# A change to a kernel

A Trainium2 kernel in raw Bass. Each change is traced through the code before it is run; then its result is given, and at the end why.

## The inputs

The reference program's inputs, by name, type and shape:

~~~text
x: float32 [3125, 256]
src: int32 [50000]
dst: int32 [50000]
edge_type_8: int32 [50000]
L0_gnn_W1: float32 [8, 256, 256]
L0_gnn_Wroot1: float32 [256, 256]
L0_gnn_b1: float32 [256]
L0_gnn_W2: float32 [8, 256, 256]
L0_gnn_Wroot2: float32 [256, 256]
L0_gnn_b2: float32 [256]
L1_gnn_W: float32 [256, 64]
L1_gnn_Wl: float32 [4, 64]
L1_gnn_Wr: float32 [4, 64]
L1_gnn_b: float32 [64]
~~~

## The kernel

This version passes the check below. Parts that the changes do not touch are left out, as marked.

~~~python
from contextlib import ExitStack
import numpy as np
import concourse.bass as bass
from concourse import mybir
F32 = mybir.dt.float32
F16 = mybir.dt.float16
I32 = mybir.dt.int32
U8 = mybir.dt.uint8
ALU = mybir.AluOpType
ACT = mybir.ActivationFunctionType
PE = mybir.EngineType.PE
DVE = mybir.EngineType.DVE
P = 128
SHIFT = 7
def build_gnn(nc, x, src, dst, etype, W1, Wroot1, b1, W2, Wroot2, b2, Wg, Wl, Wr, bg, out):
    N, D = x.shape
    E = src.shape[0]
    R = W1.shape[0]
    OD, HEADS = Wg.shape[1], Wl.shape[0]
    TILES = -(-N // P)
    TAIL = N - (TILES - 1) * P
    KH = D // P
    EP = next(p for p in range(P, 0, -1) if E % p == 0)
    EC = E // EP
    CHUNKS = -(-(E // P + TILES) // 16) * 16
    GROUPS = CHUNKS // 4
    TURNS = GROUPS // 4
    PLAIN_TURNS = 2
    assert TILES % 5 == 0 and TILES == GROUPS // 4 - 1 and GROUPS % 8 == 0 and EC % 16 == 0
    assert CHUNKS >= EC and CHUNKS >= E // P + TILES and CHUNKS <= 512
    assert KH == 2 and HEADS * OD == D
    YC = R * D // 512
    BESIDE = {PLAIN_TURNS: ("hist", 2, 0), PLAIN_TURNS + 1: ("hist", 3, 2 * 5 * YC),
# ... lines 34 to 36 left out
    HC = TILES * R
    TW = OD + HEADS
    AW = D + HEADS
    EPS_LN, EPS_ROW, SLOPE = 1e-5, 1e-12, 0.2
    y_dram = nc.dram_tensor("y_rows", (TILES * P * R, D), F32, kind="Internal").ap()
    tab_dram = nc.dram_tensor("attention_rows", (TILES * P, TW), F32, kind="Internal").ap()
    y_tiles = y_dram.rearrange("(t p r) d -> p t (r d)", p=P, r=R)
    tab_tiles = tab_dram.rearrange("(t p) c -> p t c", p=P)
    with ExitStack() as ctx:
        def sb(name, shape, dt):
            return ctx.enter_context(nc.sbuf_tensor(name, shape, dt))
        def sem(name):
            return ctx.enter_context(nc.semaphore(name))
# ... lines 50 to 55 stand in the diff
        lane_no = sb("lane_no", [P, 1], F32)
        ident = sb("ident", [P, P], F32)
        ident16 = sb("ident16", [P, P], F16)
        before = sb("before", [P, P], F32)
        ones = sb("ones", [P, P], F32)
        zeros16 = sb("zeros16", [P, CHUNKS], F16)
        eps_col = sb("eps_col", [P, 1], F32)
        bias1 = sb("bias1", [P, D], F32)
        bias2 = sb("bias2", [P, D], F32)
        biasg = sb("biasg", [P, OD], F32)
        xb = sb("xb", [P, TILES * D], F32)
        acc = sb("acc", [P, TILES * AW], F32)
        feed = sb("feed", [P, 5, D], F32)
        hT = sb("hT", [P, 5, D], F32)
        w_sb = sb("w_sb", [P, KH, R * D], F32)
# ... lines 71 to 76 stand in the diff
        head_w = sb("head_w", [OD, OD + 2 * HEADS], F32)
        x1T = sb("x1T", [OD, 5, P], F32)
        tabst = sb("tabst", [P, TILES, TW], F32)
        el_tab = sb("el_tab", [P, TILES * HEADS], F32)
        src_i = sb("src_i", [EP, EC], I32)
        dst_i = sb("dst_i", [EP, EC], I32)
        et_i = sb("et_i", [EP, EC], I32)
        lists = sb("lists", [EP, 9, CHUNKS], F32)
        tmp_i, tmp2_i, low_i = (lists[:, k, :].bitcast(I32) for k in range(3))
        tile_f, pos, tile_rel = (lists[:, k, :] for k in range(3, 6))
        run = lists[:, 6:8, :]
        low16 = lists[:, 8, 0:CHUNKS // 2].bitcast(F16)
        n_in = sb("n_in", [EP, TILES], F32)
        tot_i = sb("tot_i", [P, TILES], I32)
        nch = sb("nch", [P, TILES], F32)
        cend = sb("cend", [P, TILES], F32)
        start = sb("start", [P, TILES], F32)
        tid_f = sb("tid_f", [1, CHUNKS], F32)
# ... lines 95 to 114 left out
        wide = cols[0:EP, 0:8 * CHUNKS].bitcast(F16).rearrange("p (s c) -> p s c", c=CHUNKS)
        lanes, lanes_hi, lanes_lo = (cols[0:EP, 8 * (CHUNKS + k * P):8 * (CHUNKS + (k + 1) * P)].bitcast(F16)
                                     .rearrange("p (b l u) -> p b l u", b=4, u=4) for k in range(3))
        for n, o in enumerate(orders):
            o.member = cols[0:EP, n * TILES * CHUNKS // 4:(n + 1) * TILES * CHUNKS // 4].bitcast(U8).rearrange(
                "p (k c) -> p k c", c=CHUNKS)
        arhs = cols[:, 0:16 * AW].rearrange("p (s c) -> p s c", c=AW)
        arows = cols[:, 16 * AW:16 * (AW + TW)].rearrange("p (s c) -> p s c", c=TW)
        rows = sb("rows", [P, 16, D], F32)
        ystage = rows[:, :, :].rearrange("p s d -> p (s d)").rearrange("p (n w) -> p n w", w=512)
        idx_ring = sb("idx_ring", [P, 32], I32)
        hot = sb("hot", [P, 16, P], F32)
        hots = sb("hots", [P, 16 * P], F32)
        hot16 = hots[:, 0:8 * P].bitcast(F16).rearrange("p (s n) -> p s n", n=P)
        hotT = hots[:, 8 * P:16 * P].rearrange("p (a n) -> p a n", a=2)
# ... lines 130 to 136 stand in the diff
        stats_done, sqrt_done = sem("stats_done"), sem("sqrt_done")
        normed = sem("normed")
        fed, turned, hT_done = sem("fed"), sem("turned"), sem("hT_done")
        y_prod = sem("y_prod")
        y_out = sem("y_out")
        y_stored = [sem(f"y_stored{n}") for n in range(YC)]
        root_prod, root_out = sem("root_prod"), sem("root_out")
        counts_ready = sem("counts_ready")
        counts_summed, counts_read = sem("counts_summed"), sem("counts_read")
        hist_ready, hist_used = sem("hist_ready"), sem("hist_used")
        rcnt_done = sem("rcnt_done")
        perm_lane, perm_ready = sem("perm_lane"), sem("perm_ready")
        perm_hi, perm_used = sem("perm_hi"), sem("perm_used")
        order_done = sem("order_done")
        idx_placed, pool_passed = sem("idx_placed"), sem("pool_passed")
        landed = [sem(f"landed{s}") for s in range(16)]
        hot_ready, turnT, hotT_done = sem("hot_ready"), sem("turnT"), sem("hotT_done")
        looked, picked, hot_w = sem("looked"), sem("picked"), sem("hot_w")
        summed1, added1 = sem("summed1"), sem("added1")
        hot2, summed2, added2 = sem("hot2"), sem("summed2"), sem("added2")
        x1_prod, x1_out, tab_prod, tab_out = sem("x1_prod"), sem("x1_out"), sem("tab_prod"), sem("tab_out")
        tab_stored = sem("tab_stored")
        hot3, turnT3, hotT3, looked3 = sem("hot3"), sem("turnT3"), sem("hotT3"), sem("looked3")
        z_sum, z_done, e_done, rhs_done = sem("z_sum"), sem("z_done"), sem("e_done"), sem("rhs_done")
        hot3_w, summed3, added3 = sem("hot3_w"), sem("summed3"), sem("added3")
        value_done, below, plus_done = sem("value_done"), sem("below"), sem("plus_done")
        exp_done, out_done, out_stored = sem("exp_done"), sem("out_done"), sem("out_stored")
        def at_least(eng, s, value):
            if not (isinstance(value, int) and value <= 0):
                eng.wait_ge(s, value)
        def turns(eng, step, lag, count=GROUPS, ring=4, peel=0):
            first = peel or (2 if lag >= 2 else 1)
            for i in range(first):
                for q in range(ring):
                    step(i, q)
            with eng.Fori(first, count // ring) as i:
                for q in range(ring):
                    step(i, q)
            for q in range(lag):
                step(count // ring, q)
        def item(i, q, lag, count=GROUPS, ring=4):
            i2, q2 = i + (q - lag) // ring, (q - lag) % ring
            there = not isinstance(i, int) or 0 <= ring * i2 + q2 < count
            return there, ring * i2 + q2, i2, q2
        def tile_ids(engine, o, g):
            _, ids = nc.values_load_multi_w_load_instructions(
                o.tid[0:1, bass.ds(4 * g, 4)], engines=[engine], min_val=0, max_val=TILES - 1,
                skip_runtime_bounds_check_because="the ids are clamped to TILES - 1 when they are made")
            return ids
        def node_tile(t, width=D):
            return bass.ds(t * width, width)
        def block_numbers(q, n, blocks, first):
            at = first + (q * YC + n) * blocks
            return range(at, at + blocks)
# ... lines 191 to 209 stand in the diff
            sp.dma_start(wg_sb[:, :, :], Wg.rearrange("(k p) e -> p k e", p=P)).then_inc(wg_in, 16)
            with nc.allow_non_contiguous_dma(reason="two 64 x 4 matrices, turned"):
                sp.dma_start(head_w[:, OD:OD + HEADS], Wr.rearrange("h o -> o h")).then_inc(wg_in, 16)
                sp.dma_start(head_w[:, OD + HEADS:], Wl.rearrange("h o -> o h")).then_inc(wg_in, 16)
            def store_y(layer):
                with sp.Fori(0, TILES) as t:
                    for n in range(YC):
                        sp.wait_ge(y_out, (t + layer * TILES) * YC + n + 1)
                        sp.dma_start(y_tiles[:, bass.ds(t, 1), n * 512:(n + 1) * 512],
                                     ystage[:, n:n + 1, :]).then_inc(y_stored[n], 16)
            store_y(0)
            sp.wait_ge(root_prod, TILES)
            load_weights(W2, Wroot2, w2_in)
            sp.wait_ge(added1, CHUNKS)
            store_y(1)
            for n in range(5):
                sp.wait_ge(tab_out, (n + 1) * TILES // 5)
                part = slice(n * TILES // 5, (n + 1) * TILES // 5)
                sp.dma_start(tab_tiles[:, part, :], tabst[:, part, :]).then_inc(tab_stored, 16)
            for t in range(0, TILES, 5):
                sp.wait_ge(out_done, t // 5 + 1)
                last = t + 5 >= TILES
                full = TILES - 1 - t if last else 5
                sp.dma_start(out[t * P:(t + full) * P, :].rearrange("(t p) d -> p t d", p=P),
                             xb[:, t * D:(t + full) * D].rearrange("p (t d) -> p t d", d=D)).then_inc(out_stored, 16)
                if last:
                    sp.dma_start(out[(TILES - 1) * P:, :], xb[0:TAIL, (TILES - 1) * D:]).then_inc(out_stored, 16)
            sp.wait_ge(out_stored, 16 * (-(-TILES // 5) + 1))
        @block.gpsimd
        def _(pool):
            pool.iota(iota16[:, :], [[1, 512]], base=0, channel_multiplier=0,
                      allow_small_or_imprecise_dtypes=True).then_inc(pool_const, 1)
            pool.iota(iota4[:, :, :], [[1, P], [0, 4]], base=0, channel_multiplier=0,
                      allow_small_or_imprecise_dtypes=True).then_inc(pool_const, 1)
            pool.iota(lane_no[:, :], [[1, 1]], base=0, channel_multiplier=1,
                      allow_small_or_imprecise_dtypes=True).then_inc(pool_const, 1)
# ... lines 246 to 253 stand in the diff
            def gather(layer, o, table, ring, used):
                def place(q, g):
                    pool.tensor_copy(idx_ring[:, 4 * q:4 * q + 4], o.idx[:, bass.ds(4 * g, 4)]).then_inc(idx_placed, 1)
                def step(i, q):
                    g = 8 * i + q
                    at_least(pool, used, g - 3)
                    pool.wait_ge(idx_placed, g + 1 + layer * (GROUPS + 1))
                    pool.sem_inc(pool_passed, 1)
                    for u in range(4):
                        if u == 2:
                            place((q + 1) % 8, g + 1)
                        s = 4 * (q % 4) + u
                        pool.indirect_dma_start(
                            out=ring[:, s, :], out_offset=None, in_=table,
                            in_offset=bass.IndirectOffsetOnAxis(ap=idx_ring[:, 4 * q + u:4 * q + u + 1], axis=0),
                        ).then_inc(landed[s], 16)
                place(0, 0)
                turns(pool, step, 0, GROUPS, 8)
            feed_tiles(0)
            pool.wait_ge(order_done, 1)
            for n in range(YC):
                pool.wait_ge(y_stored[n], 16 * TILES)
            gather(0, by_dst, y_dram, rows, summed1)
            pool.wait_ge(added1, CHUNKS)
            feed_tiles(1)
# ... lines 279 to 285 stand in the diff
            for n in range(5):
                pool.wait_ge(plus_done, n + 1)
                xs = xb[:, 5 * n * D:5 * (n + 1) * D]
                pool.tensor_tensor(xs, xs, expo[:, (n % 2) * 5 * D:(n % 2 + 1) * 5 * D], ALU.add).then_inc(out_done, 1)
        @block.tensor
        def _(pe):
            def turn_tile(i, q, phase):
                there, t, _, tq = item(i, q, 0, TILES, 5)
                if there:
                    pe.wait_ge(fed, t + 1 + phase * TILES)
                    at_least(pe, hT_done, t + phase * TILES)
                    for k in range(KH):
                        last = pe.transpose(turn_ps[:, k * P:(k + 1) * P], feed[:, tq, k * P:(k + 1) * P], ident[:, :])
                    last.then_inc(turned, 1)
            def product_tile(i, q, layer, beside=None):
                there, t, _, tq = item(i, q, 1, TILES, 5)
                if there:
                    pe.wait_ge(hT_done, t + 1 + layer * TILES)
                    for n in range(YC):
                        at_least(pe, y_out, (t + layer * TILES) * YC + n - 1)
                        for k in range(KH):
                            last = pe.matmul(bank[n % 2][:, :], hT[:, tq, k * P:(k + 1) * P],
                                             w_sb[:, k, n * 512:(n + 1) * 512], start=(k == 0), stop=(k == KH - 1))
                        last.then_inc(y_prod, 1)
# ... lines 310 to 312 left out
                    for k in range(KH):
                        last = pe.matmul(root_ps[:, 0:D], hT[:, tq, k * P:(k + 1) * P], wroot_sb[:, k, :],
                                         start=(k == 0), stop=(k == KH - 1))
                    last.then_inc(root_prod, 1)
            def histogram(c4, b):
                pe.wait_ge(hist_ready, c4 + 1)
                for u in range(4):
                    last = pe.matmul(hist_ps[:, 0:HC], lanes[:, b, :, u], wide[:, 4 * b + u, 0:HC],
                                     start=False, stop=False, skip_group_check=True)
                last.then_inc(hist_used, 1)
            def permute(c4, b):
                pe.wait_ge(perm_ready, c4 + 1)
                pe.wait_ge(perm_hi, c4 + 1)
                for u in range(4):
                    pe.matmul(perm_ps[0][:, 0:CHUNKS], lanes_hi[:, b, :, u], wide[:, 4 * b + u, :],
                              start=False, stop=False, skip_group_check=True)
                    last = pe.matmul(perm_ps[1][:, 0:CHUNKS], lanes_lo[:, b, :, u], wide[:, 4 * b + u, :],
                                     start=False, stop=False, skip_group_check=True)
                last.then_inc(perm_used, 1)
            def open_sum(ps, width):
                pe.matmul(ps[:, 0:width], zeros16[:, 0:P], zeros16[:, 0:width], start=True, stop=False,
                          skip_group_check=True)
            def sum_counts(n):
                pe.wait_ge(counts_ready, n + 1)
                at_least(pe, counts_read, n)
                pe.matmul(count_ps[:, 0:TILES], ones[0:EP, :], n_in[:, :], start=True, stop=True)
# ... lines 339 to 351 stand in the diff
            for i, (kind, blocks, first) in BESIDE.items():
                if first == 0:
                    if kind == "hist":
                        open_sum(hist_ps, HC)
# ... lines 356 to 358 left out
                def beside(q, n):
                    for c4 in block_numbers(q, n, blocks, first):
                        (histogram if kind == "hist" else permute)(c4, c4 % 4)
                for q in range(5):
                    turn_tile(i, q, 0)
                    product_tile(i, q, 0, lambda n: beside(q, n))
            layer1(TILES // 5, 0)
            with pe.Fori(PERM_BESIDE // 4, GROUPS // 4) as i:
# ... lines 367 to 370 left out
            def turn_hot(g, gq, ready, read_out, done):
                pe.wait_ge(ready, g + 1)
                at_least(pe, read_out, g - 1)
                for u in range(4):
                    last = pe.transpose(turn16[gq % 2][:, u * P:(u + 1) * P], hot16[:, 4 * gq + u, :], ident16[:, :])
                last.then_inc(done, 1)
            def look_up(g, gq, ids, table, width, ready, used, done):
                pe.wait_ge(ready, g + 1)
                at_least(pe, used, g - 1)
                for u in range(4):
                    last = pe.matmul(bank[4 + gq % 2][:, u * width:(u + 1) * width],
                                     hotT[:, gq % 2, u * P:(u + 1) * P], table[:, node_tile(ids[u], width)],
                                     start=True, stop=True)
                last.then_inc(done, 1)
            def sum_rows(g, gi, gq, layer, ready, added, done):
                pe.wait_ge(ready, g + 1)
                at_least(pe, added, 4 * (g - 1))
                for u in range(4):
                    s = 4 * gq + u
                    pe.wait_ge(landed[s], 16 * (gi + 1 + layer * TURNS))
                    last = pe.matmul(bank[2 * (gq % 2) + u // 2][:, (u % 2) * D:(u % 2 + 1) * D],
                                     hot[:, s, :], rows[:, s, :], start=True, stop=True)
                last.then_inc(done, 1)
            def step1(i, q):
                there, g, _, gq = item(i, q, 0)
                if there:
                    turn_hot(g, gq, hot_ready, hotT_done, turnT)
                there, g, _, gq = item(i, q, 1)
# ... lines 399 to 410 left out
            sum_counts(1)
            with pe.Fori(1, TILES // 5) as i:
# ... lines 413 to 417 left out
            def step2(i, q):
                there, g, gi, gq = item(i, q, 1)
                if there:
                    sum_rows(g, gi, gq, 1, hot2, added2, summed2)
                    permute(g + GROUPS, gq)
            turns(pe, step2, 1)
            pe.wait_ge(wg_in, 48)
            def table_rows(i, q):
                turn_tile(i, q, 2)
# ... lines 427 to 442 stand in the diff
            pe.wait_ge(order_done, 2)
            def step3(i, q):
                there, g, gi, gq = item(i, q, 4)
                if there:
                    pe.wait_ge(rhs_done, g + 1)
                    pe.wait_ge(hot3_w, g + 1)
                    for u in range(4):
                        s = 4 * gq + u
                        at_least(pe, added3, 4 * (g - 1) + u + 1)
                        last = pe.matmul(bank[u][:, 0:AW], hot[:, s, :], arhs[:, s, :], start=True, stop=True)
                        last.then_inc(summed3, 1)
                there, g, _, gq = item(i, q, 1)
                if there:
                    look_up(g, gq, tile_ids(PE, by_src, g), el_tab, HEADS, hotT3, z_done, looked3)
                there, g, _, gq = item(i, q, 0)
                if there:
                    turn_hot(g, gq, hot3, hotT3, turnT3)
# ... lines 460 to 468 stand in the diff
                    act.wait_ge(turned, t + 1 + phase * TILES)
                    if phase < 2:
                        at_least(act, root_prod, t - 4 + phase * TILES)
                    else:
                        at_least(act, x1_prod, t - 4)
                    act.activation(hT[:, tq, :], turn_ps[:, 0:D], ACT.Relu).then_inc(hT_done, 1)
            def pieces_out(i, q, layer, beside=None):
# ... lines 476 to 486 stand in the diff
                act.wait_ge(perm_lane, g + before_ + 1)
                for u in range(4):
                    last = act.activation(lanes_hi[:, b, :, u], lanes[:, b, :, u], ACT.Copy,
# ... lines 490 to 501 stand in the diff
            _, blocks, first = BESIDE[PLAIN_TURNS + 2]
            def beside(q, n):
                for c4 in block_numbers(q, n, blocks, first):
                    high_lanes(c4, c4 % 4, by_dst, 0)
            for q in range(5):
                turned_out(PLAIN_TURNS + 2, q, 0)
                pieces_out(PLAIN_TURNS + 2, q, 0, lambda n: beside(q, n))
            layer1(TILES // 5, 0)
            with act.Fori(PERM_BESIDE // 4, GROUPS // 4) as i:
                for b in range(4):
                    high_lanes(4 * i + b, b, by_dst, 0)
            def hot_turned(g, gq, turned_, used):
                act.wait_ge(turned_, g + 1)
                at_least(act, used, g - 1)
                return act.activation(hotT[:, gq % 2, :], turn16[gq % 2][:, 0:512], ACT.Copy)
            def step1(i, q):
                there, g, _, gq = item(i, q, 0)
                if there:
                    hot_turned(g, gq, turnT, looked).then_inc(hotT_done, 1)
                there, g, _, gq = item(i, q, 2)
                if there:
                    act.wait_ge(picked, g + 1)
                    at_least(act, summed1, g - 3)
                    for u in range(4):
                        last = act.activation(hot[:, 4 * gq + u, :], hot16[:, 4 * gq + u, :], ACT.Copy,
                                              scale=weight[:, bass.ds(4 * g + u, 1)])
                    last.then_inc(hot_w, 1)
            turns(act, step1, 2)
            def layer2(i, q):
                turned_out(i, q, 1)
# ... lines 532 to 546 stand in the diff
                    act.wait_ge(z_done, g + 1)
                    at_least(act, summed3, 4 * (g - 3))
                    act.activation(arhs[:, 4 * gq:4 * gq + 4, D:AW], zbuf[:, gq, :, :], ACT.Exp).then_inc(e_done, 1)
                    act.activation(hot[:, 4 * gq:4 * gq + 4, :], hot16[:, 4 * gq:4 * gq + 4, :],
                                   ACT.Copy).then_inc(hot3_w, 1)
                there, g, _, gq = item(i, q, 0)
                if there:
                    hot_turned(g, gq, turnT3, looked3).then_inc(hotT3, 1)
            turns(act, step3, 2)
            for n in range(5):
                act.wait_ge(value_done, n + 1)
                at_least(act, out_done, n - 1)
                e5 = expo[:, (n % 2) * 5 * D:(n % 2 + 1) * 5 * D].rearrange("p (t d) -> p t d", t=5)
                v5 = acc[:, :].rearrange("p (t c) -> p t c", c=AW)[:, 5 * n:5 * n + 5, 0:D]
# ... lines 561 to 564 left out
                act.activation(e5, e5, ACT.Copy, bias=-1.0).then_inc(exp_done, 1)
        @block.vector
        def _(dve):
            linked = [0]
            def link(ins):
# ... lines 570 to 589 stand in the diff
                                              op0=ALU.mult, op1=ALU.add))
                return tmp_i[:, real]
            def count(n, o, key, payload):
                link(dve.tensor_scalar(tmp_i[:, real], key, SHIFT, None, ALU.arith_shift_right))
                link(dve.tensor_copy(tile_f[:, real], tmp_i[:, real]))
                at_least(dve, counts_summed, n)
                for k in range(TILES):
                    dve.tensor_scalar(o.member[:, k, :], tile_f[:, :], float(k), None, ALU.is_equal, ALU.add,
                                      accum_out=n_in[:, k:k + 1])
                link(dve.drain())
                dve.nop().then_inc(counts_ready, 1)
                link(dve.tensor_scalar(low_i[:, real], key, P - 1, None, ALU.bitwise_and))
                if n == 0:
                    link(dve.tensor_copy(low16[:, real], low_i[:, real]))
                    link(dve.scalar_tensor_tensor(out=tile_rel[:, real], in0=tile_f[:, real], scalar=float(R),
                                                  in1=et_i[:, :], op0=ALU.mult, op1=ALU.add))
# ... lines 606 to 609 left out
                link(dve.scalar_tensor_tensor(out=pos[:, real], in0=tmp2_i[:, real], scalar=float(P),
                                              in1=low_i[:, real], op0=ALU.mult, op1=ALU.add))
                link(dve.tensor_scalar(o.lo[:, real], pos[:, real], 1.0, None, ALU.add))
            def place(n, o):
                dve.wait_ge(counts_summed, n + 1)
                link(dve.tensor_scalar(tot_i[:, :], count_ps[:, 0:TILES], float(P - 1), None, ALU.add))
                link(dve.tensor_scalar(tot_i[:, :], tot_i[:, :], SHIFT, None, ALU.arith_shift_right))
                link(dve.tensor_copy(nch[:, :], tot_i[:, :]))
                link(dve.tensor_tensor_scan(cend[:, :], nch[:, :], zeros16[:, 0:TILES], 0.0, ALU.add, ALU.add))
                link(dve.tensor_tensor(start[:, :], cend[:, :], nch[:, :], ALU.subtract))
                link(dve.scalar_tensor_tensor(out=start[:, :], in0=start[:, :], scalar=float(P),
                                              in1=count_ps[:, TILES:2 * TILES], op0=ALU.mult, op1=ALU.add))
                dve.nop().then_inc(counts_read, 1)
# ... lines 623 to 634 stand in the diff
                link(dve.tensor_copy(o.chunk[:, :], tmp2_i[:, :]))
                link(dve.tensor_scalar(tmp2_i[:, :], tmp_i[:, :], P - 1, None, ALU.bitwise_and))
                link(dve.tensor_copy(o.lane[:, :], tmp2_i[:, :]))
            def four(columns, g):
                return columns[:, bass.ds(4 * g, 4)].unsqueeze(1).broadcast_to([EP, P, 4])
            def columns(g, b, o, before_):
                at_least(dve, perm_used, g + before_ - 3)
                dve.tensor_tensor(lanes[:, b, :, :], iota4[0:EP, :, :], four(o.lane, g),
                                  ALU.is_equal).then_inc(perm_lane, 1)
                for u in range(4):
                    dve.tensor_scalar(wide[:, 4 * b + u, :], iota16[0:EP, 0:CHUNKS], o.chunk[:, bass.ds(4 * g + u, 1)],
                                      None, ALU.is_equal)
                dve.wait_ge(perm_lane, g + before_ + 1)
                dve.tensor_tensor(lanes_lo[:, b, :, :], lanes[:, b, :, :], four(o.lo, g),
                                  ALU.mult).then_inc(perm_ready, 1)
            def finish_order(o, n):
                dve.wait_ge(perm_used, GROUPS * (n + 1))
                hi, lo = perm_ps[0][:, 0:CHUNKS], perm_ps[1][:, 0:CHUNKS]
                link(dve.tensor_scalar(slot_i[:, :], lo, -1.0, 0.0, ALU.add, ALU.max))
                link(dve.tensor_scalar(slot2_i[:, :], slot_i[:, :], SHIFT, None, ALU.arith_shift_right))
                link(dve.scalar_tensor_tensor(out=o.idx[:, 0:CHUNKS], in0=hi, scalar=16.0, in1=slot2_i[:, :],
                                              op0=ALU.mult, op1=ALU.add))
                link(dve.tensor_scalar(empty[:, :], lo, 0.0, None, ALU.is_equal))
                link(dve.tensor_scalar(slot2_i[:, :], slot_i[:, :], P - 1, None, ALU.bitwise_and))
                link(dve.scalar_tensor_tensor(out=o.loc[:, :], in0=empty[:, :], scalar=-float(P), in1=slot2_i[:, :],
                                              op0=ALU.mult, op1=ALU.add))
# ... lines 661 to 663 left out
                dve.nop().then_inc(order_done, 1)
            link(dve.memset(zeros16[:, :], 0.0))
            link(dve.memset(xb[:, (TILES - 1) * D:], 0.0))
            link(dve.memset(eps_col[:, :], EPS_LN))
# ... lines 668 to 671 left out
                link(dve.memset(o.lo[:, :], 0.0))
                link(dve.memset(o.idx[:, CHUNKS:], 0))
            dve.wait_ge(pool_const, 3)
            link(dve.tensor_scalar(ident[:, :], iota16[:, 0:P], lane_no[:, 0:1], None, ALU.is_equal))
            link(dve.tensor_scalar(ident16[:, :], iota16[:, 0:P], lane_no[:, 0:1], None, ALU.is_equal))
# ... lines 677 to 686 stand in the diff
                g = 4 * i + b
                at_least(dve, hist_used, g - 3)
                dve.tensor_tensor(lanes[:, b, :, :], iota4[0:EP, :, :], four(low16, g), ALU.is_equal)
                for u in range(4):
                    last = dve.tensor_scalar(wide[:, 4 * b + u, 0:HC], iota16[0:EP, 0:HC],
                                             tile_rel[:, bass.ds(4 * g + u, 1)], None, ALU.is_equal)
                last.then_inc(hist_ready, 1)
            turns(dve, hist_block, 0, EC // 4, 4)
            def permute_dst(i, q):
                columns(4 * i + q, q, by_dst, 0)
                if q == 3 and not isinstance(i, int):
                    dve.wait_ge(root_out, i)
                    at_tile = acc[:, node_tile(i - 1)]
                    dve.tensor_tensor(at_tile, at_tile, bias1[:, :], ALU.add)
            dve.wait_ge(hist_used, EC // 4)
            turns(dve, permute_dst, 0)
            link(dve.tensor_scalar(rcnt[:, :], hist_ps[:, 0:HC], 1.0, None, ALU.max))
            link(dve.reciprocal(rcnt[:, :], rcnt[:, :]))
            dve.nop().then_inc(rcnt_done, 1)
            finish_order(by_dst, 0)
            def add_sum(g, u, ids, source, added, target, width):
                at_least(dve, added, 4 * g + u)
                to = target[:, node_tile(ids[u], width)]
                dve.tensor_tensor(to, source, to, ALU.add).then_inc(added, 1)
            def conv_sum(gq, u):
                return bank[2 * (gq % 2) + u // 2][:, (u % 2) * D:(u % 2 + 1) * D]
            def step1(i, q):
                there, g, _, gq = item(i, q, 0)
                if there:
                    at_least(dve, hot_w, g - 3)
                    for u in range(4):
                        last = dve.tensor_scalar(hot16[:, 4 * gq + u, :], iota16[:, 0:P],
                                                 by_dst.loc[:, bass.ds(4 * g + u, 1)], None, ALU.is_equal)
                    last.then_inc(hot_ready, 1)
                there, g, _, gq = item(i, q, 2)
                if there:
                    dve.wait_ge(looked, g + 1)
                    at_least(dve, picked, g)
                    for u in range(4):
                        last = dve.scalar_tensor_tensor(out=trash[:, u, :], in0=iota16[:, 0:R],
                                                        scalar=et_f[:, bass.ds(4 * g + u, 1)],
                                                        in1=bank[4 + gq % 2][:, u * R:(u + 1) * R], op0=ALU.is_equal,
                                                        op1=ALU.mult, accum_out=weight[:, bass.ds(4 * g + u, 1)])
                    last.then_inc(picked, 1)
                there, g, _, gq = item(i, q, 4)
                if there:
                    ids = tile_ids(DVE, by_dst, g)
                    dve.wait_ge(summed1, g + 1)
                    for u in range(4):
                        add_sum(g, u, ids, conv_sum(gq, u), added1, acc, D)
            turns(dve, step1, 4)
# ... lines 738 to 745 stand in the diff
                dve.wait_ge(root_out, t + 1 + TILES)
# ... lines 747 to 752 stand in the diff
                if there2:
                    ids = tile_ids(DVE, by_dst, g2)
                if here:
                    at_least(dve, summed2, g - 3)
                if there2:
                    dve.wait_ge(summed2, g2 + 1)
                for u in range(4):
                    if here:
                        last = dve.tensor_scalar(hot[:, 4 * gq + u, :], iota16[:, 0:P],
                                                 by_dst.loc[:, bass.ds(4 * g + u, 1)],
                                                 weight[:, bass.ds(4 * g + u, 1)], ALU.is_equal, ALU.mult)
                        if u == 3:
                            last.then_inc(hot2, 1)
                    if there2:
                        add_sum(g2, u, ids, conv_sum(gq2, u), added2, xb, D)
                if here:
# ... lines 769 to 784 stand in the diff
                dve.wait_ge(looked3, g + 1)
                at_least(dve, e_done, g - 3)
                dve.tensor_tensor(zbuf[:, gq, :, :],
                                  bank[4 + gq % 2][:, 0:4 * HEADS].rearrange("p (u h) -> p u h", u=4),
                                  arows[:, 4 * gq:4 * gq + 4, OD:TW], ALU.add).then_inc(z_sum, 1)
                dve.wait_ge(z_sum, g + 1)
                zf = zbuf[:, gq, :, :].rearrange("p u h -> p (u h)")
                dve.scalar_tensor_tensor(out=zf, in0=zf, scalar=SLOPE, in1=zf, op0=ALU.mult,
                                         op1=ALU.max).then_inc(z_done, 1)
            def step3(i, q):
                here, g, _, gq = item(i, q, 0)
                there2, g2, gi2, gq2 = item(i, q, 2)
                there3, g3, _, gq3 = item(i, q, 3)
                there5, g5, _, gq5 = item(i, q, 5)
                if there5:
                    ids = tile_ids(DVE, by_src, g5)
                if here:
                    at_least(dve, hot3_w, g - 3)
                for u in range(4):
                    if here:
                        ins = dve.tensor_scalar(hot16[:, 4 * gq + u, :], iota16[:, 0:P],
# ... lines 806 to 829 left out
            for n in range(6):
                if n < 5:
# ... lines 832 to 834 left out
                    dve.tensor_tensor(v, v, biasg[:, :].unsqueeze(1).unsqueeze(1).broadcast_to([P, 5, HEADS, OD]),
                                      ALU.add).then_inc(value_done, 1)
                if n:
# ... lines 838 to 840 left out
                    dve.scalar_tensor_tensor(out=e5, in0=v5, scalar=0.0, in1=e5, op0=ALU.max,
                                             op1=ALU.add).then_inc(plus_done, 1)
# ... lines 843 to 858 left out
~~~

## The check

Each version is built for the chip and then run in the instruction-level simulator with its race detector on. The run must end, and the outputs must be finite and agree with the reference within bounds. A version can fail by a data race, a semaphore race, a deadlock, NaN or inf, wrong values, a read of memory that it has not written, or a refusal by the build. The simulator fills memory that was never written with NaN and refuses most reads of bytes that still belong to an earlier tile.

## Change 1, to the kernel above

~~~diff
--- before.py
+++ after.py
@@ -50,6 +50,7 @@
         bank = [ctx.enter_context(nc.psum_tensor(f"bank{i}", [P, 512], F32)) for i in range(6)]
         turn16 = [ctx.enter_context(nc.psum_tensor(f"turn16_{i}", [P, 1024], F16)) for i in range(2)]
         root_ps, turn_ps, count_ps, hist_ps = bank[2:6]
+        x1_ps, tab_ps = (bank[0], bank[1]), (bank[2], bank[4])
         perm_ps = [t[:, :].bitcast(F32) for t in turn16]
         iota16 = sb("iota16", [P, 512], F16)
         iota4 = sb("iota4", [P, P, 4], F16)
@@ -71,6 +72,7 @@
         wroot_sb = sb("wroot_sb", [P, KH, D], F32)
         stats = sb("stats", [P, TILES, 6], F32)
         mv = sb("mv", [P, TILES, 2], F32)
+        warm = sb("warm", [P, 1], F32)
         rstd = sb("rstd", [P, TILES], F32)
         rcnt = sb("rcnt", [P, HC], F32)
         wg_sb = sb("wg_sb", [P, KH, OD], F32)
@@ -130,7 +132,7 @@
         zbuf = sb("zbuf", [P, 4, 4, HEADS], F32)
         trash = sb("trash", [P, 4, R], F32)
         expo = rows[:, :, :].rearrange("p s d -> p (s d)")
-        x_in, e_in, b_in = sem("x_in"), sem("e_in"), sem("b_in")
+        x_first, x_in, e_in, b_in = sem("x_first"), sem("x_in"), sem("e_in"), sem("b_in")
         w1_in, w2_in, wg_in = sem("w1_in"), sem("w2_in"), sem("wg_in")
         pool_const, const_done = sem("pool_const"), sem("const_done")
         dve_link = sem("dve_link")
@@ -191,19 +193,22 @@
         block = ctx.enter_context(nc.Block())
         @block.sync
         def _(sp):
+            def load_x(first, last, done):
+                sp.dma_start(xb[:, first * D:last * D].rearrange("p (t d) -> p t d", d=D),
+                             x[first * P:last * P, :].rearrange("(t p) d -> p t d", p=P)).then_inc(done, 16)
+            load_x(0, 5, x_first)
             sp.dma_start(dst_i[:, :], dst.rearrange("(p c) -> p c", p=EP)).then_inc(e_in, 16)
             sp.dma_start(src_i[:, :], src.rearrange("(p c) -> p c", p=EP)).then_inc(e_in, 16)
             sp.dma_start(et_i[:, :], etype.rearrange("(p c) -> p c", p=EP)).then_inc(e_in, 16)
-            sp.wait_ge(const_done, 1)
-            sp.dma_start(xb[:, 0:(TILES - 1) * D].rearrange("p (t d) -> p t d", d=D),
-                         x[0:(TILES - 1) * P, :].rearrange("(t p) d -> p t d", p=P)).then_inc(x_in, 16)
-            sp.dma_start(xb[0:TAIL, (TILES - 1) * D:], x[(TILES - 1) * P:, :]).then_inc(x_in, 16)
             def load_weights(W, Wroot, done):
                 for k in range(KH):
                     sp.dma_start(w_sb[:, k, :].rearrange("p (r e) -> p r e", r=R),
                                  W[:, k * P:(k + 1) * P, :].rearrange("r p e -> p r e")).then_inc(done, 16)
                 sp.dma_start(wroot_sb[:, :, :], Wroot.rearrange("(k p) e -> p k e", p=P)).then_inc(done, 16)
             load_weights(W1, Wroot1, w1_in)
+            sp.wait_ge(const_done, 1)
+            load_x(5, TILES - 1, x_in)
+            sp.dma_start(xb[0:TAIL, (TILES - 1) * D:], x[(TILES - 1) * P:, :]).then_inc(x_in, 16)
             sp.dma_start(bias1[:, :], b1.unsqueeze(0).broadcast_to([P, D])).then_inc(b_in, 16)
             sp.dma_start(bias2[:, :], b2.unsqueeze(0).broadcast_to([P, D])).then_inc(b_in, 16)
             sp.dma_start(biasg[:, :], bg.unsqueeze(0).broadcast_to([P, OD])).then_inc(b_in, 16)
@@ -246,8 +251,8 @@
             def feed_tiles(phase):
                 def step(i, q):
                     t = 5 * i + q
-                    if phase != 1:
-                        pool.wait_ge(normed, t + 1 + phase // 2 * TILES)
+                    if phase == 0:
+                        pool.wait_ge(normed, t + 1)
                     at_least(pool, turned, t - 4 + phase * TILES)
                     pool.tensor_copy(feed[:, q, :], acc[:, node_tile(t)]).then_inc(fed, 1)
                 turns(pool, step, 0, TILES, 5)
@@ -279,7 +284,6 @@
             for n in range(YC):
                 pool.wait_ge(y_stored[n], 32 * TILES)
             gather(1, by_dst, y_dram, rows, summed2)
-            feed_tiles(2)
             pool.wait_ge(order_done, 2)
             pool.wait_ge(tab_stored, 80)
             gather(2, by_src, tab_dram, arows, rhs_done)
@@ -339,13 +343,14 @@
                 pe.matmul(count_ps[:, TILES:2 * TILES], before[0:EP, :], n_in[:, :],
                           start=True, stop=True).then_inc(counts_summed, 1)
             pe.wait_ge(const_done, 1)
-            sum_counts(0)
             pe.wait_ge(w1_in, 16 * (KH + 1))
             def layer1(i, q):
                 turn_tile(i, q, 0)
                 product_tile(i, q, 0)
             for q in range(5):
                 layer1(0, q)
+                if q == 2:
+                    sum_counts(0)
             with pe.Fori(1, PLAIN_TURNS) as i:
                 for q in range(5):
                     layer1(i, q)
@@ -427,16 +432,16 @@
                 there, t, _, tq = item(i, q, 1, TILES, 5)
                 if there:
                     pe.wait_ge(hT_done, t + 1 + 2 * TILES)
-                    at_least(pe, x1_out, t)
+                    at_least(pe, x1_out, t if tq == 0 else t - 1)
                     for k in range(KH):
-                        last = pe.matmul(bank[0][0:OD, 0:P], wg_sb[:, k, :], hT[:, tq, k * P:(k + 1) * P],
+                        last = pe.matmul(x1_ps[tq % 2][0:OD, 0:P], wg_sb[:, k, :], hT[:, tq, k * P:(k + 1) * P],
                                          start=(k == 0), stop=(k == KH - 1))
                     last.then_inc(x1_prod, 1)
                 there, t, _, tq = item(i, q, 2, TILES, 5)
                 if there:
                     pe.wait_ge(x1_out, t + 1)
-                    at_least(pe, tab_out, t)
-                    pe.matmul(bank[1][:, 0:TW + HEADS], x1T[:, tq, :], head_w[:, :],
+                    at_least(pe, tab_out, t if tq == 0 else t - 1)
+                    pe.matmul(tab_ps[tq % 2][:, 0:TW + HEADS], x1T[:, tq, :], head_w[:, :],
                               start=True, stop=True).then_inc(tab_prod, 1)
             turns(pe, table_rows, 2, TILES, 5)
             pe.wait_ge(tab_out, TILES)
@@ -460,9 +465,10 @@
             turns(pe, step3, 4)
         @block.scalar
         def _(act):
-            def square_roots(n):
+            def square_roots(n, first, last):
                 act.wait_ge(stats_done, n + 1)
-                act.activation(rstd[:, :], mv[:, :, 1], ACT.Sqrt, bias=eps_col[:, 0:1]).then_inc(sqrt_done, 1)
+                act.activation(rstd[:, first:last], mv[:, first:last, 1], ACT.Sqrt,
+                               bias=eps_col[:, 0:1]).then_inc(sqrt_done, 1)
             def turned_out(i, q, phase):
                 there, t, _, tq = item(i, q, 0, TILES, 5)
                 if there:
@@ -476,11 +482,11 @@
                 there, t, _, tq = item(i, q, 1, TILES, 5)
                 if there:
                     for n in range(YC):
+                        if beside:
+                            beside(n)
                         act.wait_ge(y_prod, (t + layer * TILES) * YC + n + 1)
                         at_least(act, y_stored[n], 16 * (t + layer * TILES))
                         act.activation(ystage[:, n, :], bank[n % 2][:, :], ACT.Copy).then_inc(y_out, 1)
-                        if beside:
-                            beside(n)
                     act.wait_ge(root_prod, t + 1 + layer * TILES)
                     act.activation(acc[:, node_tile(t)], root_ps[:, 0:D], ACT.Copy).then_inc(root_out, 1)
             def high_lanes(g, b, o, before_):
@@ -490,12 +496,15 @@
                                           scale=o.hi[:, bass.ds(4 * g + u, 1)])
                 last.then_inc(perm_hi, 1)
             act.wait_ge(const_done, 1)
-            square_roots(0)
+            act.activation(warm[:, :], eps_col[:, :], ACT.Sqrt)
+            square_roots(0, 0, 5)
             def layer1(i, q):
                 turned_out(i, q, 0)
                 pieces_out(i, q, 0)
             for q in range(5):
                 layer1(0, q)
+                if q == 2:
+                    square_roots(1, 5, TILES)
             with act.Fori(1, PLAIN_TURNS + 2) as i:
                 for q in range(5):
                     layer1(i, q)
@@ -532,15 +541,31 @@
                 pieces_out(i, q, 1)
             turns(act, layer2, 1, TILES, 5)
             turns(act, lambda i, q: high_lanes(4 * i + q, q, by_src, GROUPS), 0)
-            square_roots(1)
+            square_roots(2, 0, 5)
             def table_rows(i, q):
                 turned_out(i, q, 2)
                 there, t, _, tq = item(i, q, 1, TILES, 5)
                 if there:
                     act.wait_ge(x1_prod, t + 1)
                     at_least(act, tab_prod, t - 4)
-                    act.activation(x1T[:, tq, :], bank[0][0:OD, 0:P], ACT.Copy).then_inc(x1_out, 1)
-            turns(act, table_rows, 1, TILES, 5, 2)
+                    act.activation(x1T[:, tq, :], x1_ps[tq % 2][0:OD, 0:P], ACT.Copy).then_inc(x1_out, 1)
+                there, t, _, tq = item(i, q, 2, TILES, 5)
+                if there:
+                    act.wait_ge(tab_prod, t + 1)
+                    act.activation(tabst[:, bass.ds(t, 1), :].rearrange("p a c -> p (a c)"),
+                                   tab_ps[tq % 2][:, 0:TW], ACT.Copy)
+                    act.activation(el_tab[:, node_tile(t, HEADS)], tab_ps[tq % 2][:, TW:TW + HEADS],
+                                   ACT.Copy).then_inc(tab_out, 1)
+            for q in range(5):
+                table_rows(0, q)
+            square_roots(3, 5, TILES)
+            for q in range(5):
+                table_rows(1, q)
+            with act.Fori(2, TILES // 5) as i:
+                for q in range(5):
+                    table_rows(i, q)
+            table_rows(TILES // 5, 0)
+            table_rows(TILES // 5, 1)
             def step3(i, q):
                 there, g, _, gq = item(i, q, 2)
                 if there:
@@ -570,20 +595,32 @@
                 linked[0] += 1
                 ins.then_inc(dve_link, 1)
                 dve.wait_ge(dve_link, linked[0])
-            def norm_tiles(n):
-                with dve.Fori(0, TILES) as t:
-                    dve.bn_stats(stats[:, bass.ds(t, 1), :].rearrange("p a b -> p (a b)"), xb[:, node_tile(t)])
+            def norm_tiles(n, first, last, place_):
+                with dve.Fori(first // 5, last // 5) as i:
+                    for q in range(5):
+                        t = 5 * i + q
+                        dve.bn_stats(stats[:, bass.ds(t, 1), :].rearrange("p a b -> p (a b)"), xb[:, node_tile(t)])
                 link(dve.drain())
-                for t in range(TILES):
+                for t in range(first, last):
                     dve.bn_aggr(mv[:, t, :], stats[:, t, :])
                 link(dve.drain())
                 dve.nop().then_inc(stats_done, 1)
                 dve.wait_ge(sqrt_done, n + 1)
-                link(dve.reciprocal(rstd[:, :], rstd[:, :]))
-                with dve.Fori(0, TILES) as t:
-                    dve.tensor_scalar(acc[:, node_tile(t)], xb[:, node_tile(t)],
+                link(dve.reciprocal(rstd[:, first:last], rstd[:, first:last]))
+                def normalise(i, q):
+                    t = 5 * i + q
+                    to, signal = place_(t, q)
+                    dve.tensor_scalar(to, xb[:, node_tile(t)],
                                       mv[:, bass.ds(t, 1), 0:1].rearrange("p a b -> p (a b)"),
-                                      rstd[:, bass.ds(t, 1)], ALU.subtract, ALU.mult).then_inc(normed, 1)
+                                      rstd[:, bass.ds(t, 1)], ALU.subtract, ALU.mult).then_inc(signal, 1)
+                with dve.Fori(first // 5, last // 5) as i:
+                    for q in range(5):
+                        normalise(i, q)
+            def to_acc(t, q):
+                return acc[:, node_tile(t)], normed
+            def to_feed(t, q):
+                dve.wait_ge(turned, t - 4 + 2 * TILES)
+                return feed[:, q, :], fed
             real = slice(0, EC)
             def conv_row():
                 link(dve.scalar_tensor_tensor(out=tmp_i[:, real], in0=src_i[:, :], scalar=float(R), in1=et_i[:, :],
@@ -623,12 +660,29 @@
                 link(dve.tensor_scalar(start[:, :], start[:, :], -1.0, None, ALU.add))
                 link(dve.memset(pos[:, :], -1.0))
                 link(dve.memset(tid_f[:, :], 0.0))
+                base = linked[0]
+                def scan(k):
+                    if k >= 2:
+                        dve.wait_ge(dve_link, base + 3 * k - 3)
+                    linked[0] += 1
+                    dve.tensor_tensor_scan(run[:, k % 2, :], o.member[:, k, :], zeros16[0:EP, :],
+                                           start[0:EP, k:k + 1], ALU.add, ALU.add).then_inc(dve_link, 1)
+                scan(0)
                 for k in range(TILES):
-                    link(dve.tensor_tensor_scan(run[:, k % 2, :], o.member[:, k, :], zeros16[0:EP, :],
-                                                start[0:EP, k:k + 1], ALU.add, ALU.add))
-                    link(dve.copy_predicated(pos[:, :], o.member[:, k, :], run[:, k % 2, :]))
-                    link(dve.scalar_tensor_tensor(out=tid_f[:, :], in0=iota16[0:1, 0:CHUNKS], scalar=cend[0:1, k:k + 1],
-                                                  in1=tid_f[:, :], op0=ALU.is_ge, op1=ALU.add))
+                    if k + 1 < TILES:
+                        scan(k + 1)
+                    else:
+                        linked[0] += 1
+                        dve.nop().then_inc(dve_link, 1)
+                    dve.wait_ge(dve_link, base + max(3 * k - 1, 1))
+                    linked[0] += 1
+                    dve.copy_predicated(pos[:, :], o.member[:, k, :], run[:, k % 2, :]).then_inc(dve_link, 1)
+                    if k:
+                        dve.wait_ge(dve_link, base + 3 * k + 1)
+                    linked[0] += 1
+                    dve.scalar_tensor_tensor(out=tid_f[:, :], in0=iota16[0:1, 0:CHUNKS], scalar=cend[0:1, k:k + 1],
+                                             in1=tid_f[:, :], op0=ALU.is_ge, op1=ALU.add).then_inc(dve_link, 1)
+                dve.wait_ge(dve_link, linked[0])
                 link(dve.tensor_scalar(o.tid[:, :], tid_f[:, :], float(TILES - 1), None, ALU.min))
                 link(dve.tensor_copy(tmp_i[:, :], pos[:, :]))
                 link(dve.tensor_scalar(tmp2_i[:, :], tmp_i[:, :], SHIFT, None, ALU.arith_shift_right))
@@ -677,10 +731,12 @@
             link(dve.tensor_scalar(before[:, :], iota16[:, 0:P], lane_no[:, 0:1], None, ALU.is_gt))
             link(dve.tensor_scalar(head_w[:, 0:OD], iota16[0:OD, 0:OD], lane_no[0:OD, 0:1], None, ALU.is_equal))
             dve.nop().then_inc(const_done, 1)
+            dve.wait_ge(x_first, 16)
+            norm_tiles(0, 0, 5, to_acc)
             dve.wait_ge(e_in, 48)
             count(0, by_dst, dst_i[:, :], conv_row)
             dve.wait_ge(x_in, 32)
-            norm_tiles(0)
+            norm_tiles(1, 5, TILES, to_acc)
             place(0, by_dst)
             dve.wait_ge(b_in, 48)
             def hist_block(i, b):
@@ -738,8 +794,10 @@
             dve.wait_ge(added1, CHUNKS)
             count(1, by_src, src_i[:, :], lambda: dst_i[:, :])
             place(1, by_src)
-            with dve.Fori(0, TILES) as t:
-                dve.tensor_tensor(xb[:, node_tile(t)], xb[:, node_tile(t)], bias2[:, :], ALU.add)
+            with dve.Fori(0, TILES // 5) as i:
+                for q in range(5):
+                    at_tile = xb[:, node_tile(5 * i + q)]
+                    dve.tensor_tensor(at_tile, at_tile, bias2[:, :], ALU.add)
             link(dve.drain())
             def root2(i, q):
                 t = 5 * i + q
@@ -747,6 +805,7 @@
                 dve.tensor_tensor(xb[:, node_tile(t)], acc[:, node_tile(t)], xb[:, node_tile(t)], ALU.add)
             turns(dve, root2, 0, TILES, 5)
             link(dve.drain())
+            link(dve.memset(acc[:, :], 0.0))
             def step2(i, q):
                 here, g, _, gq = item(i, q, 0)
                 there2, g2, _, gq2 = item(i, q, 2)
@@ -769,16 +828,9 @@
                     columns(g, gq, by_src, GROUPS)
             turns(dve, step2, 2)
             dve.wait_ge(added2, CHUNKS)
-            norm_tiles(1)
+            norm_tiles(2, 0, 5, to_feed)
+            norm_tiles(3, 5, TILES, to_feed)
             finish_order(by_src, 1)
-            def table_rows(i, q):
-                t = 5 * i + q
-                dve.wait_ge(tab_prod, t + 1)
-                dve.tensor_copy(tabst[:, bass.ds(t, 1), :].rearrange("p a c -> p (a c)"), bank[1][:, 0:TW])
-                dve.tensor_copy(el_tab[:, node_tile(t, HEADS)], bank[1][:, TW:TW + HEADS]).then_inc(tab_out, 1)
-            turns(dve, table_rows, 0, TILES, 5)
-            dve.wait_ge(fed, 3 * TILES)
-            link(dve.memset(acc[:, :], 0.0))
             def scores(g, gi, gq):
                 for u in range(4):
                     dve.wait_ge(landed[4 * gq + u], 16 * (gi + 1 + 2 * TURNS))
~~~

### Trace

1. The hunks in order.
- Names: `x1_ps` = banks 0 and 1, `tab_ps` = banks 2 and 4; `warm` [128,1]; semaphore `x_first`.
- SP: tiles 0-4 of x first, weights before the rest, `const_done` wait later.
- Pool: `feed_tiles(2)` goes.
- PE: `sum_counts(0)` after `layer1(0, 2)`; x1 and table products alternate banks.
- ACT: split square roots, `beside(n)` ahead of the piece copy, table evacuation taken from DVE.
- DVE: split `norm_tiles`, `to_feed` writing `feed`, the `place` scan loop pipelined on `dve_link`, `memset(acc)` moved before step2.

2. Sizes. `TILES` is odd (`GROUPS % 8 == 0`, `TILES == GROUPS // 4 - 1`) and the output loop covers five fives, so TILES = 25, GROUPS = 104, CHUNKS = 416. `warm` and the semaphore are small.

3. Are the early x bytes safe? `load_x(0, 5)` writes xb columns 0 to 5D; the DVE memset covers only tile 24, and its load still follows `const_done`. `norm_tiles(0, 0, 5)` waits `x_first` 16; `norm_tiles(1, ...)` waits `x_in` 32, from two DMAs. All bytes have a wait. `warm` reads `eps_col` after `const_done`, and nobody reads `warm`.

4. Can the start deadlock? DVE feeds normed 1-5, then count(0) raises `counts_ready` without needing PE. PE does steps q=0..2 (tiles 0-2 turned, products 0 and 1), then sums. ACT after the same steps waits `stats_done` 2, which needs only `x_in`. SP reaches `store_y` without PE, so `y_stored` for tile 1 comes. DVE then gets `sqrt_done` 2 and writes acc tiles 5-24. No cycle. rstd and mv columns 0:5 and 5:25 are disjoint.

5. `beside(n)` before `y_prod`: ACT's high lanes for block c4 need `perm_lane`, so `perm_used` >= c4-3. PE reaches block group n once `y_out` covers piece n-2, which ACT has passed before its own `beside(n)`. PE and ACT then advance together in the same blocks. Closed for the printed waits; the PE beside call itself is left out.

6. Second norm. `to_feed` waits `turned >= t - 4 + 50`: t=0 needs 46 (tile 20 of phase 1), t=5 needs 51 (tile 0 of phase 2), t=24 needs 70. Each is the previous reader of slot q. `fed` passes 50 before DVE adds, because PE's phase 1 consumed all Pool increments and DVE waited `added2`. norm(3) needs `sqrt_done` 4; ACT gives it after q=0..4, needing turned tiles 0-4, x1 0-3, table 0-2. PE can do these with fed = 55. No deadlock.

7. Alternating banks. x1 for tq 0,1,2,3,4 uses banks 0,1,0,1,0; tile 5 is bank 0 again, just after tile 4, and waits `x1_out >= t`. Tile 6 uses bank 1, last held by tile 3, and waits t-1. Tile 24: bank 0, last held by tile 22, waits 23. The table banks go the same way. Bank 2 was last read by DVE for layer 2 sums and bank 4 by `place(1)`, both before DVE fed phase 2. `turn_ps` is bank 3, untouched. PE waits `tab_out` TILES before step3. ACT's two table copies count once on the second; ACT's queue is strict FIFO. Trailing steps cover x1 24 and tables 23 and 24.

8. `memset(acc)` sits after root2, which has waited every layer 2 `root_out`; Pool's phase 1 copies precede those through fed and turned. The printed step2 writes xb. By-products of the removed DVE table loop: step3 starts sooner, but `landed` still depends on `tab_stored`. Closed.

9. The `place` loop, with increments numbered from base. scan0=1, scan1=2, copy0=3, tid0=4, scan2=5, copy1=6, tid1=7, scan3=8. In general scan(k)=3k-1, copy(k)=3k+3, tid(k)=3k+4. k=0: copy0 waits 1, met by scan0. k=1: scan2 waits 3 (copy0, which frees run[0]); copy1 waits 2; tid1 waits 4 (tid0). k=12: scan13 waits 36, which is copy11; copy12 waits 35, scan12; tid12 waits 37, tid11. In all these trips the order copy(k-1) before copy(k) comes from the wait inside scan(k+1), value 3k.

10. Last trip, k=24. There is no scan(25), so its wait at base+72 does not exist. The else branch is `dve.nop().then_inc(dve_link, 1)`, number 74. Then `dve.wait_ge(dve_link, base + max(3 * k - 1, 1))` asks only 71. copy(23) is number 72 and tid(23) 73. `copy_predicated(pos[:, :], o.member[:, 24, :], ...)` therefore writes the pos array that copy(23) writes, with no wait on copy(23). Does an earlier wait cover it? tid(23) waited base+70. No.

11. Does the engine's queue order close it? The Trainium skill's Vector engine page says the DRAIN does not make a same-engine read-after-write safe, and the Bass code guards overwrites too: `at_least(dve, picked, g)` guards the reused `trash` and `add_sum` waits on `added` each time. The pair is a write over a write of all of pos (a merge, needing its old contents).

12. The nop worsens it. The Trainium skill's PSUM page says a nop is a sequencer instruction whose increment can fire while earlier engine work is in flight. After tid(22)=70, the nop could bring the count to 71 before scan24 finishes, so copy(24) might read `run[:, 0, :]` while scan24 writes it. The closing `wait_ge(dve_link, linked[0])` expects 75 + base - 0 increments: scans 25, copies 25, tids 25, nop 1 = 76, equal to tid24 = 3*24+4 = 76; the 75 just written is corrected to 76. Totals agree, so no hang.

13. Weighing. Deadlock, banks and the moved memset close. The hole on pos, in the final trip of both `place` calls, exists on every schedule in the wait graph. Finite values would probably still be right, since the masks are disjoint, so the race detector is what would report it, as an unordered access to pos (or run); the nop's ambiguous increment is the second reading. The forecast is a data race, with some doubt whether the detector orders same-engine writes.

Verdict before the run: it fails with a data race (chance of passing: 30 in 100).

### Result

The version failed with a data race.

~~~text
RaceCondition: Single-core race (core 0)
READ(lists) without proper synchronization with prior op WRITE(lists) which is DVE instruction #208, but this READ is only synchronized with DVE instructions through #207.
Prior Instruction I-7624 : DVE TensorScalarPtr wait:S[dve_link]>=111 out=[dt.float32@lists_set+2496:[[3744, 125], [1, 416]]] in=[dt.uint8@cols_set+9984:[[25600, 125], [1, 416]], dt.float32@start_set+24:[[25, 125], [1, 1]], dt.float16@zeros16_set:[[416, 125], [1, 416]]] op0=AluOpType.add reverse0=False op1=AluOpType.add reverse1=False apply_transpose=False is_tensor_scalar_addr=False is_scalar_tensor_tensor=True is_tensor_tensor_scan=True negate_second_output=False  update:S[dve_link]++1
Current Instruction I-7631 : DVE CopyPredicated wait:S[dve_link]>=113 out=[dt.float32@lists_set+1664:[[3744, 125], [1, 416]]] in=[dt.uint8@cols_set+9984:[[25600, 125], [1, 416]], dt.float32@lists_set+2496:[[3744, 125], [1, 416]]]  update:S[dve_link]++1
~~~

## Trying a fix

Step 12 found it: with base 42, the message's waits are 111 for scan(24) and 113 for its reader, whose 71st increment the `nop` can supply early. The repair here is to drop that increment and also supply step 10's missing wait for copy(23), base + 72.

~~~diff
--- before.py
+++ after.py
@@ -673,6 +673,5 @@
                         scan(k + 1)
                     else:
-                        linked[0] += 1
-                        dve.nop().then_inc(dve_link, 1)
+                        dve.wait_ge(dve_link, base + 3 * k)
                     dve.wait_ge(dve_link, base + max(3 * k - 1, 1))
                     linked[0] += 1
~~~

Without the `nop`, scan(24), copy(23) and tid(23) still give 71, 72 and 73; copy(24) gives 74 and tid(24) 75. The wait for 72 covers both `run` and `pos`, as the one inside scan(k+1) does in earlier trips. The wait of tid(24) for 73 and the closing wait for 75 can both be met. The remaining risk is a later fault in the second norm or the table rows, which this early race would have hidden. Chance of passing: 85 in 100.

The patched version failed with a data race.

~~~text
RaceCondition: Single-core race (core 0)
WRITE(idx_ring) without proper synchronization with prior op WRITE(idx_ring) which is Pool instruction #1098, but this WRITE is only synchronized with Pool instructions through #1093.
Prior Instruction I-1016 :  PL TensorCopy out=[dt.int32@idx_ring_set:[[32, 128], [1, 4]]] in=[dt.int32@dst_idx_set:R[Pool_tmp_1023][[420, 128], [1, 4]]]  update:S[idx_placed]++1
Current Instruction I-1035 :  PL TensorCopy wait:S[tab_stored]>=80 out=[dt.int32@idx_ring_set:[[32, 128], [1, 4]]] in=[dt.int32@src_idx_set:[[420, 128], [1, 4]]]  update:S[idx_placed]++1
~~~

### A second try, on top of the first

The first fault no longer shows; a second one does, in Pool. Both instructions write the first four columns of `idx_ring`. The current one waits for `tab_stored` 80 and reads `src_idx`: it is `place(0, 0)` of `gather(2, ...)`. The prior one, Pool #1098, is the last `place` of `gather(1, ...)`: at g = 103 it fills slot (7 + 1) % 8 = 0 for g = 104, which no step uses. Step 103 waits only for `idx_placed` 104 + 105 = 209, and that copy is number 210. The removed `feed_tiles(2)` closed this: Pool's later copies raised `fed`, PE waited for it, and Pool waited for `turned`. `tab_stored` no longer carries a later Pool increment. A repair can supply a wait for 210 before slot 0 is rewritten. Placing it inside `gather` covers layer 1 as well.

~~~diff
--- before.py
+++ after.py
@@ -273,4 +273,5 @@
                             in_offset=bass.IndirectOffsetOnAxis(ap=idx_ring[:, 4 * q + u:4 * q + u + 1], axis=0),
                         ).then_inc(landed[s], 16)
+                at_least(pool, idx_placed, layer * (GROUPS + 1))
                 place(0, 0)
                 turns(pool, step, 0, GROUPS, 8)
~~~

Each gather raises `idx_placed` 105 times, so the new waits ask for nothing, 105 and 210. All those increments come from earlier Pool copies, so none can hang. The other slots were already covered by the waits inside `step`, and the `tab_stored` chain covers the index reads of the layer 2 gathers. The risk left is another ordering that the removed Pool feed or DVE table loop carried into `step3`. Chance of passing: 80 in 100.

The patched version passed the check.

The run confirms that the two patches together satisfy the check; no run tested dropping the `nop` apart from asking 72, and the patched version was not run on a chip. Both waits supply missing order, so this is a cure. For layer 1 the new wait is redundant, since `feed_tiles(1)` already orders Pool. No other printed place needs mending.

## Why change 1 failed

The deciding rule is that an increment which a wait did not count, and which could supply one that it did count, is safe only when ordered after the wait or after the increments that it counted. The nop's is neither; the Trainium skill's PSUM page likewise says that a nop's increment is no completion signal. Before the change, `link` waited after each instruction.

The second fault has another rule: removing a phase also removes the order that its semaphores carried, here Pool's round trip through PE.

Harm on a chip is unclear for the scan. copy(23) and tid(23) lie between the pair, and the Vector engine page measured that one intervening operation removes the stale read, though not for a scan. For the `idx_ring` pair no harm is shown either: both copies cover the same 128 partitions, so each Q7 core overwrites only what it wrote itself, and it starts its share of the later copy after finishing its share of the earlier one. There the check asks for order that the code did not state.

The trace in hindsight. The outcome was forecast, and the reported pair was found but ranked second. Step 12 decided it: "`run[:, 0, :]` while scan24 writes it". Step 13 put `pos` first and called "the nop's ambiguous increment" merely "the second reading". The `pos` pair of step 10 was named by no message; the patched version orders it too. The two messages settle the doubt of step 13, whether the detector orders same-engine writes: the first demanded synchronisation for a read after a write in DVE, the second for a write over a write in Pool. Step 5 rests on a left-out PE call, as it says. Step 8 treats only the DVE side of the shortened table phase: no step asks what removing `feed_tiles(2)` does to Pool, and the second run failed there. That values would stay right was a guess.

To carry over. When same-engine waits are replaced by counted ones on a shared semaphore, unroll the last trip: check which increments could meet its wait, and treat one attached to a nop as able to arrive before earlier engine instructions finish. When a phase is removed, ask on each engine which later write relied on its waits.
